# A change to a kernel

A Trainium2 kernel in Tile. Each change is traced through the code before it is run; then its result is given, and at the end why.

## The inputs

From the reference program:

~~~python
kernel_name = 'mk_gps_d1_gnn_r16_424d7e'
~~~

The reference program's inputs, by name, type and shape:

~~~text
x: float32 [3125, 512]
src: int32 [53125]
dst: int32 [53125]
L0_gnn_w_self: float32 [512, 512]
L0_gnn_w_neigh: float32 [512, 512]
L0_gnn_bias: float32 [512]
L0_gnn_gamma: float32 [512]
L0_gnn_beta: float32 [512]
L0_mix_Wq: float32 [512, 512]
L0_mix_Wk: float32 [512, 512]
L0_mix_Wv: float32 [512, 512]
L0_mix_Wo: float32 [512, 512]
L0_mix_omega_q: float32 [64, 64]
L0_mix_omega_k: float32 [64, 64]
L0_ffn_gate_w: float32 [512, 8]
L0_ffn_gate_b: float32 [8]
L0_ffn_w1: float32 [8, 512, 1024]
L0_ffn_b1: float32 [8, 1024]
L0_ffn_w2: float32 [8, 1024, 512]
L0_ffn_b2: float32 [8, 512]
~~~

## The kernel

This version passes the check below. Parts that the changes do not touch are left out, as marked.

~~~python
from contextlib import ExitStack, nullcontext
import concourse.bass as bass
import concourse.tile as tile
from concourse import mybir
from concourse._compat import with_exitstack
from concourse.masks import make_identity
F32 = mybir.dt.float32
F32R = mybir.dt.float32r
F16 = mybir.dt.float16
I32 = mybir.dt.int32
AF = mybir.ActivationFunctionType
OP = mybir.AluOpType
AX = mybir.AxisListType
ET = mybir.EngineType
P = 128
N = 3125
D = 512
NT = 25
# ... lines 19 to 27 stand in the diff
CH = 416
NEP = CH * P
BN = 32
NBK = -(-N // BN)
CB = 5
WIN = CB * P
TABR = NP + P
E, F = 8, 1024
FC = F // P
SL = 256
MAXB = -(-N // SL)
CAP = MAXB * SL
CT = CAP // P
NB = (2 * N + E * (SL - 1)) // SL
ND = NB - E
# ... lines 43 to 47 left out
@with_exitstack
def gps_layer(ctx, tc, x, ed, dstr, first, sorts, src_c, dst_c, wsT, wnT, bias, gamma, beta, wq, wk, wv, wo,
              om_q, om_k, gate_w, gate_b, w1, b1, w2, b2, out):
    nc = tc.nc
    PSUM = bass.MemoryType.PSUM
    consts = ctx.enter_context(tc.tile_pool(name="consts", bufs=1))
# ... lines 54 to 61 stand in the diff
    def rows(ap, t, n=1):
        return ap[t * P:(t + n) * P, :].rearrange("(t p) d -> p t d", p=P)
    def iota(shape, name, pattern, base=0, mult=0, dt=F32, pool=consts):
        t = pool.tile(shape, dt, name=name)
        nc.gpsimd.iota(t, pattern=pattern, base=base, channel_multiplier=mult,
                       allow_small_or_imprecise_dtypes=True)
        return t
    def low(dst, s, hi):
        nc.vector.tensor_sub(dst, s, hi.bitcast(F32))
    def mm3(o, a, b, first=True, last=True):
        (ah, al), (bh, bl) = a, b
        nc.tensor.matmul(o, ah, bh, start=first, stop=False)
        nc.tensor.matmul(o, ah, bl, start=False, stop=False)
        nc.tensor.matmul(o, al, bh, start=False, stop=last)
    ident = consts.tile([P, P], F32, name="ident")
    make_identity(nc, ident)
    eps = consts.tile([P, 1], F32, name="eps")
    nc.vector.memset(eps, LN_EPS)
    ones = consts.tile([P, P], F32, name="ones")
    nc.vector.memset(ones, 1.0)
    one16 = consts.tile([P, 2], F16, name="one16")
    nc.vector.memset(one16, 1.0)
    iot = iota([P, 2 * P], "iot", [[1, 2 * P]])
    diff = iota([P, P], "diff", [[1, P]], mult=-1)
    pair = {}
    for nm, om in (("q", om_q), ("k", om_k)):
        pair[nm] = consts.tile([P, P], F32, name="pair_" + nm)
# ... lines 89 to 102 stand in the diff
    bc = {}
    for name, v, n in (("bias", bias, D), ("gamma", gamma, D), ("beta", beta, D), ("gate_b", gate_b, E)):
        bc[name] = consts.tile([P, n], F32, name="bc_" + name)
        nc.scalar.dma_start(bc[name], v.to_broadcast([P, n]))
    w_g = consts.tile([P, KC, E], F32, name="w_g")
    nc.scalar.dma_start(w_g, gate_w.rearrange("(k p) f -> p k f", p=P))
    win = consts.tile([P, NBK, CB, 2], I32, name="win")
    lg = consts.tile([P, NT, E], F32, name="lg")
    table = consts.tile([P, E * CT], F32, name="table")
    run = consts.tile([P, E], F32, name="run")
    nc.vector.memset(run, 0.0)
    table_i = consts.tile([P, E * CT], I32, name="table_i")
    plan = consts.tile([P, ND, 2], I32, name="plan")
# ... lines 116 to 127 stand in the diff
        nc.scalar.activation(rs[:, :n], mv[:, :n, 1], AF.Sqrt, bias=eps)
        nc.vector.reciprocal(rs[:, :n], rs[:, :n])
        nc.vector.scalar_tensor_tensor(of[:, :n], mv[:, :n, 0], -1.0, rs[:, :n], op0=OP.mult, op1=OP.mult)
        return rs, of
    def normed(dst, s, st, i=0):
        rs, of = st
# ... lines 134 to 152 stand in the diff
        return hi, lo
    bad_i = small.tile([1, 2], I32, name="bad_i", bufs=1)
# ... lines 155 to 161 stand in the diff
        nc.vector.tensor_copy(headf, heads)
        ds = wide("ds", I32)[:, :CH + 1]
        nc.scalar.dma_start(ds, sorts)
        df = wide("df")[:, :CH + 1]
        nc.vector.tensor_copy(df, ds)
# ... lines 167 to 169 left out
        nc.vector.scalar_tensor_tensor(junk, df[:, 1:], 0.0, df[:, :CH], op0=OP.add, op1=OP.is_lt, accum_out=bad)
        starts = []
        for u in range(2):
            edge = iota([NBK, 1], f"edge{u}", [[0, 1]], base=u * BN, mult=BN, pool=xp)
            ch = xp.tile([NBK, 1], F32, name=f"ch{u}")
            nc.vector.tensor_scalar(junk[:NBK], headf, edge, None, op0=OP.is_lt, op1=OP.add, accum_out=ch)
            nc.vector.tensor_scalar(ch, ch, -1.0, 0.0, op0=OP.add, op1=OP.max)
            ci = xp.tile([NBK, 1], I32, name=f"ci{u}")
            nc.vector.tensor_copy(ci, ch)
            pt, pf = [v[:NBK, u * P:(u + 1) * P] for v in (part, partf)]
            nc.gpsimd.indirect_dma_start(out=pt, out_offset=None, in_=dstr[:, :],
                                         in_offset=bass.IndirectOffsetOnAxis(ap=ci[:, 0:1], axis=0))
            nc.vector.tensor_copy(pf, pt)
            inn = xp.tile([NBK, 1], F32, name=f"inn{u}")
            nc.vector.tensor_scalar(junk[:NBK, :P], pf, edge, None, op0=OP.is_lt, op1=OP.add, accum_out=inn)
            st = xp.tile([NBK, 1], F32, name=f"st{u}")
            nc.vector.scalar_tensor_tensor(st, ch, float(P), inn, op0=OP.mult, op1=OP.add)
            starts.append(st)
        full = xp.tile([NBK, 1], F32, name="full")
        nc.vector.tensor_sub(full, starts[1], starts[0])
        nc.vector.tensor_scalar(full, full, float(WIN), None, op0=OP.is_gt)
        nc.vector.tensor_add(bad[:NBK], bad[:NBK], full)
        pb = mm("pb")
        nc.tensor.matmul(pb[:, :2], ones, bad.to_broadcast([P, 2]), start=True, stop=True)
        nc.vector.tensor_copy(bad_i, pb[:1, :2])
        means = iota([NBK, 1], "means", [[0, 1]], base=NEP + WIN, mult=WIN, pool=xp)
        nc.vector.tensor_sub(means, means, starts[0])
        nc.vector.scalar_tensor_tensor(means, pb[:NBK, :1], 0.0, means, op0=OP.is_gt, op1=OP.mult)
        nc.vector.tensor_add(lo_i, means, starts[0])
# ... lines 199 to 222 stand in the diff
            zero = stream.tile([P, D], F32, name="zero", tag="s")
            nc.vector.memset(zero, 0.0)
            for r in range(0, TABR, P):
                nc.sync.dma_start(tab[r:r + P, :], zero)
            before = ep.tile([P, P], F32, name="before")
            nc.vector.tensor_scalar(before, diff, 0.0, None, op0=OP.is_lt)
            spare = iota([P, 1], "spare", [[0, 1]], base=NP, mult=1, pool=ep)
            count = mm("count")
            for c in range(CH):
# ... lines 232 to 236 left out
                nc.sync.dma_start(drow, dstr[c:c + 1, :].to_broadcast([P, P]))
                dc = ep.tile([P, 1], F32, name="dc")
                nc.vector.tensor_copy(dc, dst)
                same = ep.tile([P, P], F16, name="same")
                nc.vector.tensor_scalar(same, drow, dc, None, op0=OP.is_equal)
                junk = ep.tile([P, P], F32, name="junk")
                seen = ep.tile([P, 1], F32, name="seen")
                nc.vector.scalar_tensor_tensor(junk, drow, dc, before, op0=OP.is_equal, op1=OP.mult,
# ... lines 245 to 247 left out
                nc.vector.scalar_tensor_tensor(to, seen, 0.0, to, op0=OP.is_gt, op1=OP.mult)
# ... lines 249 to 256 left out
                nc.vector.tensor_scalar(hi_f, hi_f, 1.0 / P, None, op0=OP.mult)
                oh_l = ep.tile([P, P], F16, name="oh_l")
                nc.vector.tensor_scalar(oh_l, iot[:, :P], lo_f, None, op0=OP.is_equal)
                oh_h = ep.tile([P, NT], F16, name="oh_h")
                nc.vector.tensor_scalar(oh_h, iot[:, :NT], hi_f, None, op0=OP.is_equal)
                got = stream.tile([P, 2 * D], F16, name="got", tag="s")
                nc.gpsimd.indirect_dma_start(
                    out=got, out_offset=None, in_=xh_d[:, :],
                    in_offset=bass.IndirectOffsetOnAxis(ap=src[:, 0:1], axis=0))
                pr = mm("pr")
                nc.tensor.matmul(pr, same, got[:, :D], start=True, stop=False)
                nc.tensor.matmul(pr, same, got[:, D:], start=False, stop=True)
                nc.tensor.matmul(count[:, :NT], oh_l, oh_h, start=(c == 0), stop=(c == CH - 1))
                sums = stream.tile([P, D], F32, name="sums", tag="s")
                nc.scalar.copy(sums, pr)
                nc.gpsimd.indirect_dma_start(
                    out=tab[:, :], out_offset=bass.IndirectOffsetOnAxis(ap=row[:, 0:1], axis=0),
                    in_=sums, in_offset=None, compute_op=OP.add)
            rc = ep.tile([P, NT], F32, name="rcs")
            nc.vector.tensor_scalar(rc, count[:, :NT], 1.0, None, op0=OP.max)
            nc.vector.reciprocal(rc, rc)
            for t in range(NT):
                av = stream.tile([P, D], F32, name="avg", tag="s")
                nc.sync.dma_start(av, tab[t * P:(t + 1) * P, :])
                nc.vector.tensor_scalar(av, av, rc[:, t:t + 1], None, op0=OP.mult)
                rb = stream.tile([P, 2 * D], F16, name="rb2", tag="s")
# ... lines 283 to 510 stand in the diff
    after = routep.tile([P, P], F32, name="after")
    nc.vector.tensor_scalar(after, diff, 0.0, None, op0=OP.is_gt)
    tokf = iota([P, NT], "tokf", [[P, NT]], mult=1, pool=routep)
    real = routep.tile([P, NT], F32, name="real")
    nc.vector.tensor_scalar(real, tokf, float(N), None, op0=OP.is_lt)
    tok1 = routep.tile([P, NT], F32, name="tok1")
    nc.vector.scalar_tensor_tensor(tok1, tokf, 1.0, real, op0=OP.add, op1=OP.mult)
    ebase = iota([P, E], "ebase", [[CAP, E]], pool=routep)
    routed = []
    def route(t0, n):
        rp = routep
        ts = slice(t0, t0 + n)
        def tl(shape, name, dt=F32):
            return rp.tile([P, RB * shape], dt, name=name, bufs=1)[:, :n * shape]
# ... lines 525 to 530 left out
        nc.vector.tensor_tensor(gt4, L[:, :, None, :].to_broadcast(shape4), L[:, :, :, None].to_broadcast(shape4), op=OP.is_gt)
        nc.vector.tensor_tensor(eq4, L[:, :, None, :].to_broadcast(shape4), L[:, :, :, None].to_broadcast(shape4), op=OP.is_equal)
        nc.vector.tensor_mul(eq4, eq4, lower[:, None, :, :].to_broadcast(shape4))
        nc.vector.tensor_add(gt, gt, eq)
        rank = v3(tl(E, "rank"))
        nc.vector.tensor_reduce(rank, gt4, AX.X, OP.add)
        realb = real[:, ts, None].to_broadcast([P, n, E])
        tmp = v3(tl(E, "rtmp"))
# ... lines 539 to 571 left out
        nc.vector.tensor_scalar(key, pos, float(SL), float(E), op0=OP.is_ge, op1=OP.mult)
# ... lines 573 to 580 left out
        rec = rp.tile([P, RB, 8], F32, name="rec", bufs=2)
        nc.vector.memset(rec[:, :n, :], 0.0)
        nc.vector.tensor_copy(rec[:, :n, TOK], tokf[:, ts])
        slot = [tl(1, "slot0"), tl(1, "slot1")]
        for i, (fg, fe) in enumerate(((GLO, ELO), (GHI, EHI))):
            for o, s in ((rec[:, :n, fg], ge), (rec[:, :n, fe], iot[:, None, :E].to_broadcast([P, n, E])), (slot[i], pos)):
                nc.vector.tensor_mul(tmp, lh[i], s)
                nc.vector.tensor_reduce(o, tmp, AX.X, OP.add)
        nc.vector.scalar_tensor_tensor(rec[:, :n, PLO], rec[:, :n, ELO], -float(CAP), slot[0], op0=OP.mult, op1=OP.add)
        nc.sync.dma_start(rows(xr_d, t0, n)[:, :, D:], rec[:, :n, :])
        pT = mm("pT")
        for i in range(2):
# ... lines 593 to 598 left out
            nc.vector.tensor_scalar(col, col, 1.0 / P, None, op0=OP.mult)
            for j in range(n):
                ohl = rp.tile([P, P], F32R, name="ohl", bufs=2)
                nc.vector.tensor_scalar(ohl, iot[:, :P], lane[:, j:j + 1], None, op0=OP.is_equal)
                tv = rp.tile([P, 2 * P], F32R, name="tv", bufs=2)
                nc.vector.tensor_scalar(tv, iot, col[:, j:j + 1], tok1[:, t0 + j:t0 + j + 1], op0=OP.is_equal, op1=OP.mult)
                nc.tensor.matmul(pT[:, :2 * P], ohl, tv, start=(i == 0 and j == 0), stop=(i == 1 and j == n - 1))
        if routed:
            nc.vector.tensor_add(table, table, pT[:, :E * CT])
# ... lines 608 to 631 stand in the diff
    nc.vector.tensor_tensor(need, run[:, :, None].to_broadcast([P, E, MAXB - 1]), need, op=OP.is_gt)
    nx = routep.tile([P, E], F32, name="nx")
    nc.vector.tensor_reduce(nx, need, AX.X, OP.add)
    ends = routep.tile([P, E], F32, name="ends")
    nc.vector.tensor_copy(ends[:, 0:1], nx[:, 0:1])
# ... lines 637 to 639 left out
    nc.gpsimd.iota(past, pattern=[[1, ND], [0, E - 1]], base=0, channel_multiplier=0,
                   allow_small_or_imprecise_dtypes=True)
    shape = [P, ND, E - 1]
    nc.vector.tensor_tensor(past, past, ends[:, None, :E - 1].to_broadcast(shape), op=OP.is_ge)
    nc.gpsimd.iota(eid[:, :E], pattern=[[1, E]], base=0, channel_multiplier=0,
                   allow_small_or_imprecise_dtypes=True)
    nc.vector.tensor_reduce(eid[:, E:], past, AX.X, OP.add)
    nc.vector.tensor_mul(past, past, nx[:, None, :E - 1].to_broadcast(shape))
    ej = routep.tile([P, ND], F32, name="ej")
    nc.vector.tensor_reduce(ej, past, AX.X, OP.add)
    nc.vector.tensor_sub(ej, iota([P, ND], "nth", [[1, ND]], base=1, pool=routep), ej)
# ... lines 651 to 653 left out
    nc.vector.tensor_scalar(pl3[:, :, 1], eid[:, E:], float(CT), None, op0=OP.mult)
    nc.vector.scalar_tensor_tensor(pl3[:, :, 1], ej, float(SL // P), pl3[:, :, 1], op0=OP.mult, op1=OP.add)
    nc.vector.memset(later[:, 0:1], float((E - 1) * SL))
    nc.vector.tensor_scalar(later[:, 1:], ends[:, :E - 1], float(SL), float((E - 1) * SL), op0=OP.mult, op1=OP.add)
# ... lines 658 to 661 left out
    main.close()
    with tc.tile_pool(name="ffn", bufs=2) as fp, tc.tile_pool(name="ps4", bufs=2, space=PSUM) as ps:
        pace = []
        def block(b):
            if b < E:
                we, c1_s, c2_s = slice(b, b + 1), slice(b, b + 1), slice(b, b + 1)
                tk = table_i[:, b * CT:b * CT + 2]
            else:
# ... lines 670 to 672 left out
                we = bass.ds(e, 1)
                tk = fp.tile([P, 2], I32, name="tk")
                nc.sync.dma_start(tk, t_d[:, bass.ds(tcol, 2)])
            tf = fp.tile([P, 2], F32, name="tf")
            nc.vector.tensor_copy(tf, tk)
            ti = fp.tile([P, 2], I32, name="ti")
            nc.vector.tensor_scalar(ti, tf, -1.0, 0.0, op0=OP.add, op1=OP.max)
            xb = fp.tile([P, 2, XW], F32, name="xb")
            for s in range(2):
                nc.gpsimd.indirect_dma_start(out=xb[:, s, :], out_offset=None, in_=xr_d[:, :],
# ... lines 683 to 689 stand in the diff
                hi = fp.tile([P, 1024], F32R, name="wt_hi", bufs=10)
                lo = fp.tile([P, 1024], F32R, name="wt_lo", bufs=10)
                a = src.shape[1]
                load = nc.sync.dma_start(raw.rearrange("p (a b) -> p a b", a=a), src)
                nc.scalar.copy(hi, raw)
                low(lo, raw, hi)
                pace.append(load)
                return [u.rearrange("p (a b) -> p a b", a=a) for u in (hi, lo)]
            a1 = [piece(w1[we].rearrange("o (k p) f -> p (o k) f", p=P)[:, :, i * 256:(i + 1) * 256])
                  for i in range(FC // 2)]
            xh = fp.tile([P, KC, SL], F32R, name="xh")
            xl = fp.tile([P, KC, SL], F32R, name="xl")
            for k in range(0, KC, 2):
                pt = ps.tile([P, 2, SL], F32, name="pte")
                for u in range(2):
                    for s in range(2):
                        nc.tensor.transpose(pt[:, u, s * P:(s + 1) * P], xb[:, s, (k + u) * P:(k + u + 1) * P], ident)
                nc.scalar.copy(xh[:, k:k + 2, :], pt)
                low(xl[:, k:k + 2, :], pt, xh[:, k:k + 2, :])
            rc = xb[:, :, D:]
            v = fp.tile([P, 8, 2], F32, name="v")
            me = eid[:, b:b + 1]
            nc.vector.tensor_scalar(v[:, 0, :], rc[:, :, ELO], me, None, op0=OP.is_equal)
            nc.vector.tensor_scalar(v[:, 1, :], rc[:, :, EHI], me, None, op0=OP.is_equal)
            at = fp.tile([P, 2, E], F32, name="at")
            nc.vector.tensor_tensor(at, iot[:, None, :E].to_broadcast([P, 2, E]),
# ... lines 716 to 732 left out
            z = fp.tile([P, 2, D], F32, name="z")
            for s in range(2):
                nc.gpsimd.indirect_dma_start(out=z[:, s, :], out_offset=None, in_=z_d[:NP + b * SL, :],
                                             in_offset=bass.IndirectOffsetOnAxis(ap=zi[:, s:s + 1], axis=0))
            hh = fp.tile([P, FC, SL], F32R, name="hh")
            hl = fp.tile([P, FC, SL], F32R, name="hl")
            for f in range(0, FC, 2):
                ph = ps.tile([P, 2, SL], F32, name="phe")
                h = fp.tile([P, 2, SL], F32, name="he")
                wh, wl = a1[f // 2]
                for u in range(2):
                    for k in range(KC):
                        sl = slice(u * P, (u + 1) * P)
                        mm3(ph[:, u, :], (wh[:, k, sl], wl[:, k, sl]), (xh[:, k, :], xl[:, k, :]), k == 0, k == KC - 1)
                    nc.scalar.activation(h[:, u, :], ph[:, u, :], AF.Relu, bias=c1[:, f + u:f + u + 1])
                nc.scalar.copy(hh[:, f:f + 2, :], h)
                low(hl[:, f:f + 2, :], h, hh[:, f:f + 2, :])
            py = [ps.tile([P, D], F32, name=f"pye{s}") for s in range(2)]
            for i in range(FC // 2):
                wh, wl = piece(w2[we].rearrange("o (k p) f -> p (o k) f", p=P)[:, 2 * i:2 * i + 2, :])
                for u in range(2):
                    f = 2 * i + u
                    for s in range(2):
                        sl = slice(s * P, (s + 1) * P)
                        mm3(py[s], (hh[:, f, sl], hl[:, f, sl]), (wh[:, u, :], wl[:, u, :]), f == 0, f == FC - 1)
            y = fp.tile([P, 2, D], F32, name="y")
# ... lines 759 to 765 stand in the diff
        for b in range(E + SURE):
            block(b)
        left = nc.values_load(more[0:1, 0:1], min_val=0, max_val=ND)
        for b0 in range(E + SURE, NB, 2):
            with tc.If(left > b0 - E):
# ... lines 771 to 776 stand in the diff
    from concourse.bass_utils import run_bass_kernel_spmd
    def given(name):
        return np.asarray(inputs[name])
    x = np.zeros((NP, D), np.float32)
    x[:N] = given("x")
    ed = np.zeros((NEP + WIN + NBK * WIN, 2), np.int32)
    ed[:, 1] = NP - 1
    own = ed[NEP + WIN:].reshape(NBK, WIN, 2)[:, :BN]
    own[:, :, 1] = np.arange(NBK * BN).reshape(NBK, BN)
# ... lines 786 to 790 left out
    arrays = {
# ... lines 792 to 794 left out
        "first": dst[:, 0][None],
# ... lines 796 to 798 left out
        "wsT": given(pre + "gnn_w_self").T,
        "wnT": given(pre + "gnn_w_neigh").T,
        "bias": given(pre + "gnn_bias")[None],
# ... lines 802 to 818 left out
    args = [nc.dram_tensor(n, a.shape, mybir.dt.from_np(a.dtype), kind="ExternalInput").ap()
# ... lines 820 to 824 left out
~~~

## The check

Each version is built for the chip and then run in the instruction-level simulator with its race detector on. The run must end, and the outputs must be finite and agree with the reference within bounds. A version can fail by a data race, a semaphore race, a deadlock, NaN or inf, wrong values, a read of memory that it has not written, or a refusal by the build. The simulator fills memory that was never written with NaN and refuses most reads of bytes that still belong to an earlier tile. Tile gives a tile its slot at its first write; tiles of one tag take their slots in the order in which the code first writes them, while other ready work may be reordered; a deadlock over slots is found when the kernel is built. The race detector takes semaphore waits and drains, with what follows from them, as order. Queue order serves between TensorE's matmuls and transposes, except in the row-tile case below; on another engine it does not order a compute instruction's write after an earlier compute instruction's read, whatever the distance. It also counts as data races, when nothing orders them, two engines on one PSUM bank and 32-partition quadrant, reads included; two matmuls from different row tiles of one tiling mode into one bank and quadrant; and two Pool instructions in which different Q7 cores both read or both write the same 16 partitions, the cores being counted from each operand's start partition. A wait on an engine's compute instruction covers its earlier compute instructions. Most reads of SBUF or PSUM bytes last written under another tensor's name are refused, padding included.

## Change 1, to the kernel above

~~~diff
--- before.py
+++ after.py
@@ -19,9 +19,8 @@
 NP = NT * P
 LAST = N - (NT - 1) * P
 KC = D // P
-SIZES = [3] * 7 + [2] * 2
-GROUPS = [(sum(SIZES[:g]), n) for g, n in enumerate(SIZES)]
-GT = max(SIZES)
+GT = 4
+GROUPS = [(g, min(GT, NT - g)) for g in range(0, NT, GT)]
 H, HD = 8, 64
 W = 2 * (HD + 1)
 NE = 53125
@@ -54,8 +53,6 @@
     dram = ctx.enter_context(tc.tile_pool(name="dram", bufs=1, space=bass.MemoryType.DRAM))
     xh_d = dram.tile([NP, 2 * D], F16, name="xh_d")
     tab = dram.tile([TABR, D], F32, name="tab")
-    ag_d = dram.tile([NP, D], F32, name="ag_d")
-    hs_d = dram.tile([NP, D], F32, name="hs_d")
     xr_d = dram.tile([NP, XW], F32, name="xr_d")
     z_d = dram.tile([NP + NB * SL, D], F32, name="z_d")
     t_d = dram.tile([P, E * CT], I32, name="t_d")
@@ -89,14 +86,10 @@
         nc.vector.memset(pair[nm], 0.0)
         for s in range(2):
             nc.sync.dma_start(pair[nm][s * HD:(s + 1) * HD, s * HD:(s + 1) * HD], om)
-    head2 = consts.tile([P, 2], F32, name="head2")
-    nc.vector.memset(head2, 0.0)
-    for s in range(2):
-        nc.vector.memset(head2[s * HD:(s + 1) * HD, s:s + 1], 1.0)
     kv = consts.tile([P, H // 2, W], F32, name="kv")
     nc.vector.memset(kv, 0.0)
     vas = []
-    for i in range(4):
+    for i in range(3):
         va = consts.tile([P, H, HD + 1], F32, name=f"va{i}")
         nc.vector.memset(va[:, :, HD:], 1.0)
         vas.append(va)
@@ -116,12 +109,11 @@
     eid = consts.tile([P, NB], F32, name="eid")
     later = consts.tile([P, E], F32, name="later")
     more = consts.tile([P, 2], I32, name="more")
-    def norm_stats(pool, srcs, tag):
+    def norm_stats(pool, srcs, tag, keep=None):
         n = len(srcs)
         st = pool.tile([P, GT, 6], F32, name="st" + tag, bufs=2)
         mv = pool.tile([P, GT, 2], F32, name="mv" + tag, bufs=2)
-        rs = pool.tile([P, GT], F32, name="rs" + tag, bufs=2)
-        of = pool.tile([P, GT], F32, name="of" + tag, bufs=2)
+        rs, of = keep or [pool.tile([P, GT], F32, name=nm + tag, bufs=2) for nm in ("rs", "of")]
         for i, s in enumerate(srcs):
             nc.vector.bn_stats(st[:, i, :], s)
             nc.vector.bn_aggr(mv[:, i, :], st[:, i, :])
@@ -134,19 +126,17 @@
         nc.scalar.activation(dst, s, AF.Identity, scale=rs[:, i:i + 1], bias=of[:, i:i + 1])
     main = ExitStack()
     ps = main.enter_context(tc.tile_pool(name="ps", bufs=1, space=PSUM))
-    big = main.enter_context(tc.tile_pool(name="big", bufs=len(GROUPS) + 1))
-    stream = main.enter_context(tc.tile_pool(name="stream", bufs=9))
+    wp = main.enter_context(tc.tile_pool(name="wp", bufs=4))
+    stream = main.enter_context(tc.tile_pool(name="stream", bufs=NS))
     small = main.enter_context(tc.tile_pool(name="small", bufs=2))
+    gp = main.enter_context(tc.tile_pool(name="gnn", bufs=2))
     def mm(name="mm"):
         return ps.tile([P, D], F32, name=name, tag="mm", bufs=5)
-    phase1 = ExitStack()
-    wp = phase1.enter_context(tc.tile_pool(name="wp", bufs=4))
-    fp = phase1.enter_context(tc.tile_pool(name="feat", bufs=2))
-    def weight(pool, ap):
-        hi = pool.tile([P, KC, D], F32R, name="w_hi", tag="hi")
-        lo = pool.tile([P, KC, D], F32R, name="w_lo", tag="lo")
+    def weight(ap):
+        hi = wp.tile([P, KC, D], F32R, name="w_hi", tag="hi")
+        lo = wp.tile([P, KC, D], F32R, name="w_lo", tag="lo")
         for k in range(KC):
-            raw = pool.tile([P, D], F32, name="w_raw", tag="raw", bufs=2)
+            raw = wp.tile([P, D], F32, name="w_raw", tag="raw", bufs=2)
             nc.sync.dma_start(raw, ap[k * P:(k + 1) * P, :])
             nc.scalar.copy(hi[:, k, :], raw)
             low(lo[:, k, :], raw, hi[:, k, :])
@@ -155,7 +145,7 @@
     lo_i = small.tile([NBK, 1], I32, name="lo_i", bufs=1)
     with tc.tile_pool(name="find", bufs=1) as xp:
         def wide(name, dt=F32):
-            return stream.tile([P, D], dt, name=name, tag="s")
+            return gp.tile([P, D], dt, name=name, tag="av", bufs=AGG)
         heads = wide("heads", I32)[:NBK, :CH]
         nc.scalar.dma_start(heads, first.to_broadcast([NBK, CH]))
         headf = wide("headf")[:NBK, :CH]
@@ -199,24 +189,28 @@
     def window(b):
         o = nc.values_load(lo_i[b:b + 1, 0:1], engines=[ET.SP], min_val=0, max_val=NEP + NBK * WIN)
         nc.sync.dma_start(win[:, b], ed[bass.ds(o, WIN), :].rearrange("(p c) t -> p c t", c=CB))
-    xn = {}
+    xns = {}
     ws = {}
+    rs0 = consts.tile([P, NT], F32, name="rs0")
+    of0 = consts.tile([P, NT], F32, name="of0")
     for g, (t0, n) in enumerate(GROUPS):
         xt = []
         for i in range(n):
             xt.append(stream.tile([P, D], F32, name="xt", tag="s"))
             nc.sync.dma_start(xt[i], x[(t0 + i) * P:(t0 + i + 1) * P, :])
-        st = norm_stats(small, xt, "0")
-        xn[g] = big.tile([P, GT, D], F32, name="xn", tag="big")
+        st = norm_stats(small, xt, "0", (rs0[:, t0:t0 + n], of0[:, t0:t0 + n]))
         for i in range(n):
             t = t0 + i
-            normed(xn[g][:, i, :], xt[i], st, i)
+            xn = gp.tile([P, D], F32, name="xn", bufs=3) if t < EARLY else gp.tile([P, D], F32, name="h")
+            normed(xn, xt[i], st, i)
+            if t < EARLY:
+                xns[t] = xn
             rb = stream.tile([P, 2 * D], F16, name="rb", tag="s")
-            nc.scalar.copy(rb[:, :D], xn[g][:, i, :])
-            nc.vector.tensor_sub(rb[:, D:], xn[g][:, i, :], rb[:, :D])
+            nc.scalar.copy(rb[:, :D], xn)
+            nc.vector.tensor_sub(rb[:, D:], xn, rb[:, :D])
             nc.scalar.dma_start(xh_d[t * P:(t + 1) * P, :], rb)
-        if g < 4:
-            ws["vkqs"[g]] = weight(wp, (wv, wk, wq, wsT)[g])
+        if g < 2:
+            ws["vk"[g]] = weight((wv, wk)[g])
     cnt = ps.tile([P, NT], F32, name="cnt")
     def any_edges():
         with tc.tile_pool(name="edge", bufs=1) as ep:
@@ -283,228 +277,227 @@
                 nc.scalar.copy(rb[:, :D], av)
                 nc.vector.tensor_sub(rb[:, D:], av, rb[:, :D])
                 nc.sync.dma_start(xh_d[t * P:(t + 1) * P, :], rb)
-    phi = {}
-    def group1(g):
-        t0, n = GROUPS[g]
-        w = n * P
-        hi, lo = [], []
+    blk = iota([P, NBK], "blk", [[BN, NBK]])
+    aggs = {}
+    def edge_steps():
+        for t in range(NT):
+            nb = min(4, NBK - 4 * t)
+            r = nb * BN
+            bs = slice(4 * t, 4 * t + nb)
+            dl = small.tile([P, CB, 4], F32, name="dl")
+            nc.vector.tensor_copy(dl[:, :, :nb], win[:, bs, :, 1].rearrange("p b c -> p c b"))
+            nc.vector.tensor_sub(dl[:, :, :nb], dl[:, :, :nb], blk[:, None, bs].to_broadcast([P, CB, nb]))
+            oh = small.tile([P, CB, 4, BN], F16, name="oh")
+            shape = [P, CB, nb, BN]
+            nc.vector.tensor_tensor(oh[:, :, :nb, :], iot[:, None, None, :BN].to_broadcast(shape),
+                                    dl[:, :, :nb, None].to_broadcast(shape), op=OP.is_equal)
+            pa = ps.tile([P, D], F32, name="pagg", bufs=2)
+            for c in range(CB):
+                got = []
+                for j in range(nb):
+                    got.append(stream.tile([P, 2 * D], F16, name="got", tag="s"))
+                    nc.gpsimd.indirect_dma_start(
+                        out=got[j], out_offset=None, in_=xh_d[:, :],
+                        in_offset=bass.IndirectOffsetOnAxis(ap=win[:, 4 * t + j, c, 0:1], axis=0))
+                for half in range(2):
+                    for j in range(nb):
+                        nc.tensor.matmul(pa[j * BN:(j + 1) * BN, :], oh[:, c, j, :],
+                                         got[j][:, half * D:(half + 1) * D],
+                                         start=(c == 0 and half == 0), stop=(c == CB - 1 and half == 1),
+                                         skip_group_check=True)
+                if c == CB - 1:
+                    for u in range(CB):
+                        nc.tensor.matmul(cnt[:r, t:t + 1], oh[:, u, :nb, :].rearrange("p b n -> p (b n)"), one16[:, :1],
+                                         start=(u == 0), stop=(u == CB - 1))
+                    rc = small.tile([P, 1], F32, name="rc")
+                    nc.vector.tensor_scalar(rc[:r], cnt[:r, t:t + 1], 1.0, None, op0=OP.max)
+                    nc.vector.reciprocal(rc[:r], rc[:r])
+                    av = aggs[t] = gp.tile([P, D], F32, name="av", tag="av", bufs=AGG)
+                    if r < P:
+                        nc.vector.memset(av, 0.0)
+                    nc.scalar.activation(av[:r], pa[:r], AF.Copy, scale=rc[:r])
+                yield t
+    steps = edge_steps()
+    clock = [0.0, 0.0, -1]
+    def spend(us):
+        clock[0] += us
+        while clock[1] and clock[0] >= clock[1] and len(aggs) < AGG:
+            clock[0] -= clock[1]
+            clock[2] = next(steps, NT)
+    def turned(s, name, scale=None):
+        pt = mm("pt_" + name)
         for k in range(KC):
-            pt = mm("pt")
-            for i in range(n):
-                nc.tensor.transpose(pt[:, i * P:(i + 1) * P], xn[g][:, i, k * P:(k + 1) * P], ident)
-            hi.append(fp.tile([P, GT * P], F32R, name="xT_hi", bufs=KC))
-            lo.append(fp.tile([P, GT * P], F32R, name="xT_lo", bufs=KC))
-            nc.scalar.copy(hi[k][:, :w], pt[:, :w])
-            low(lo[k][:, :w], pt[:, :w], hi[k][:, :w])
-        del xn[g]
-        phi[g] = big.tile([P, GT, D], F32, name="phi", tag="big")
-        vts, fks = {}, {}
-        def V(i):
-            pv = mm("pv")
-            sl = slice(i * P, (i + 1) * P)
-            for k in range(KC):
-                mm3(pv, (hi[k][:, sl], lo[k][:, sl]), [u[:, k, :] for u in ws["v"]], k == 0, k == KC - 1)
-            nc.scalar.copy(vas[(t0 + i) % len(vas)][:, :, :HD], pv.rearrange("p (h d) -> p h d", h=H))
-        def S(i):
-            pv = mm("phs")
-            sl = slice(i * P, (i + 1) * P)
-            for k in range(KC):
-                mm3(pv, (hi[k][:, sl], lo[k][:, sl]), [u[:, k, :] for u in ws["s"]], k == 0, k == KC - 1)
-            hs = fp.tile([P, D], F32, name="hs", bufs=1)
-            nc.vector.tensor_add(hs, pv, bc["bias"])
-            nc.sync.dma_start(hs_d[(t0 + i) * P:(t0 + i + 1) * P, :], hs)
-        def proj(what, m):
-            pv = mm("p" + what)[:, :w]
+            nc.tensor.transpose(pt[:, k * P:(k + 1) * P], s[:, k * P:(k + 1) * P], ident)
+        spend(0.44)
+        if name in ("q", "r"):
+            o = gp.tile([P, D], F32, name="turn", bufs=3)
+            nc.scalar.copy(o, pt)
+            return o
+        hi = gp.tile([P, D], F32R, name=name + "_hi", bufs=HB[name])
+        lo = gp.tile([P, D], F32R, name=name + "_lo", bufs=HB[name])
+        nc.scalar.copy(hi, pt)
+        low(lo, pt, hi)
+        return hi, lo
+    def times(o, s, w, first=True, last=True):
+        for k in range(KC):
+            sl = slice(k * P, (k + 1) * P)
+            mm3(o, (s[0][:, sl], s[1][:, sl]), (w[0][:, k, :], w[1][:, k, :]), first and k == 0, last and k == KC - 1)
+            spend(0.648)
+    xTs, nat, tur, fea = {}, {}, {}, {}
+    def node(t, load):
+        if t in xns:
+            xn = xns.pop(t)
+        else:
+            xt = load(t)
+            xn = gp.tile([P, D], F32, name="xn", bufs=3)
+            normed(xn, xt, (rs0, of0), t)
+        xTs[t] = turned(xn, "x")
+    def loaded(t):
+        xt = gp.tile([P, D], F32, name="x_t", bufs=3)
+        nc.sync.dma_start(xt, x[t * P:(t + 1) * P, :])
+        return xt
+    def values(t):
+        pv = mm("pv")
+        times(pv, xTs[t], ws["v"])
+        nc.scalar.copy(vas[t % len(vas)][:, :, :HD], pv.rearrange("p (h d) -> p h d", h=H))
+    def vectors(t, what):
+        pv = mm("p" + what)
+        times(pv, xTs[t], ws[what])
+        v = gp.tile([P, D], F32, name="vec")
+        sq = gp.tile([P, D], F32, name="sq")
+        nc.scalar.mul(v, pv, HD ** -0.5)
+        nc.scalar.activation(sq, v, AF.Square)
+        nk = gp.tile([P, H], F32, name="nk", bufs=3)
+        nc.vector.tensor_reduce(nk, sq.rearrange("p (h d) -> p h d", h=H), AX.X, OP.add)
+        nc.vector.tensor_scalar(nk, nk, 1e-16, -0.5, op0=OP.max, op1=OP.mult)
+        nc.scalar.activation(nk, nk, AF.Exp)
+        nc.vector.tensor_scalar(nk, nk, 1e-8, None, op0=OP.max)
+        nat[t, what] = v, nk
+    def turn_vectors(t, what):
+        v, nk = nat.pop((t, what))
+        tur[t, what] = turned(v, "q"), nk
+    def features(t, what):
+        vT, nk = tur.pop((t, what))
+        pf = mm("pf")
+        for m in range(KC):
             sl = slice(m * P, (m + 1) * P)
-            for k in range(KC):
-                mm3(pv, [u[:, k, sl] for u in ws[what]], (hi[k][:, :w], lo[k][:, :w]), k == 0, k == KC - 1)
-            vT = fp.tile([P, GT * P], F32, name="vT")
-            v2 = fp.tile([P, GT * P], F32, name="v2")
-            nc.scalar.mul(vT[:, :w], pv, HD ** -0.5)
-            nc.scalar.activation(v2[:, :w], pv, AF.Square, scale=HD ** -0.5)
-            vts[what, m] = vT, v2
-        def feats(what, m):
-            vT, v2 = vts.pop((what, m))
-            pf = mm("pf")
-            for i in range(n):
-                nc.tensor.matmul(pf[:, i * P:(i + 1) * P], vT[:, i * P:(i + 1) * P], pair[what], start=True, stop=True)
-            for i in range(n):
-                nc.tensor.matmul(pf[:, w + 2 * i:w + 2 * i + 2], v2[:, i * P:(i + 1) * P], head2, start=True, stop=True)
-            nk = fp.tile([P, 2 * GT], F32, name="nk")
-            nc.vector.tensor_scalar(nk[:, :2 * n], pf[:, w:w + 2 * n], 1e-16, -0.5, op0=OP.max, op1=OP.mult)
-            f = fp.tile([P, GT, P], F32, name="f")
-            nc.vector.tensor_scalar(f[:, :n, :], pf[:, :w].rearrange("p (i d) -> p i d", d=P), 50.0, None, op0=OP.min)
-            nc.scalar.activation(nk[:, :2 * n], nk[:, :2 * n], AF.Exp)
-            nc.scalar.activation(f[:, :n, :], f[:, :n, :], AF.Exp)
-            nc.vector.tensor_scalar(nk[:, :2 * n], nk[:, :2 * n], 1e-8, None, op0=OP.max)
-            o = f[:, :n, :] if what == "k" else phi[g][:, :n, m * P:(m + 1) * P]
-            for s in range(2):
-                sl = slice(s * HD, (s + 1) * HD)
-                nc.vector.tensor_mul(o[:, :, sl], f[:, :n, sl],
-                                     nk[:, :2 * n].rearrange("p (i s) -> p i s", s=2)[:, :, s:s + 1].to_broadcast([P, n, HD]))
-            fks[m] = f
-        def sums(m):
-            f = fks.pop(m)
-            pkv = mm("pkv")
-            for i in range(n):
-                t = t0 + i
-                r = P if t < NT - 1 else LAST
-                nc.tensor.matmul(pkv[:, :W], f[:r, i, :], vas[t % len(vas)][:r, 2 * m:2 * m + 2, :],
-                                 start=(i == 0), stop=(i == n - 1))
-            nc.vector.tensor_add(kv[:, m, :], kv[:, m, :], pkv[:, :W])
-        steps = [(V, i) for i in range(n)]
-        steps += [(proj, "k", 0), (proj, "k", 1), (feats, "k", 0), (proj, "k", 2), (feats, "k", 1), (sums, 0),
-                  (proj, "k", 3), (feats, "k", 2), (sums, 1), (proj, "q", 0), (feats, "k", 3), (sums, 2),
-                  (proj, "q", 1), (feats, "q", 0), (sums, 3), (proj, "q", 2), (feats, "q", 1),
-                  (proj, "q", 3), (feats, "q", 2), (S, 0), (feats, "q", 3)] + [(S, i) for i in range(1, n)]
-        for fn, *args in steps:
-            fn(*args)
-    blk = iota([P, NBK], "blk", [[BN, NBK]])
-    def edges(t):
-        nb = min(4, NBK - 4 * t)
-        r = nb * BN
-        bs = slice(4 * t, 4 * t + nb)
-        dl = small.tile([P, 4, CB], F32, name="dl")
-        nc.vector.tensor_copy(dl[:, :nb], win[:, bs, :, 1])
-        nc.vector.tensor_sub(dl[:, :nb], dl[:, :nb], blk[:, bs, None].to_broadcast([P, nb, CB]))
-        oh = small.tile([P, 4 * CB, BN], F16, name="oh")
-        nc.vector.tensor_tensor(oh[:, :nb * CB], iot[:, None, :BN].to_broadcast([P, nb * CB, BN]),
-                                dl[:, :nb].rearrange("p b c -> p (b c)")[:, :, None].to_broadcast([P, nb * CB, BN]),
-                                op=OP.is_equal)
-        pa = ps.tile([P, D], F32, name="pagg", bufs=2)
-        for c in range(CB):
-            got = []
-            for j in range(nb):
-                got.append(stream.tile([P, 2 * D], F16, name="got", tag="s"))
-                nc.gpsimd.indirect_dma_start(
-                    out=got[j], out_offset=None, in_=xh_d[:, :],
-                    in_offset=bass.IndirectOffsetOnAxis(ap=win[:, 4 * t + j, c, 0:1], axis=0))
-            for half in range(2):
-                for j in range(nb):
-                    nc.tensor.matmul(pa[j * BN:(j + 1) * BN, :], oh[:, j * CB + c, :],
-                                     got[j][:, half * D:(half + 1) * D],
-                                     start=(c == 0 and half == 0), stop=(c == CB - 1 and half == 1),
-                                     skip_group_check=True)
-            for j in range(nb):
-                nc.tensor.matmul(cnt[j * BN:(j + 1) * BN, t:t + 1], oh[:, j * CB + c, :], one16[:, :1],
-                                 start=(c == 0), stop=(c == CB - 1), skip_group_check=True)
-        rc = small.tile([P, 1], F32, name="rc")
-        nc.vector.tensor_scalar(rc[:r], cnt[:r, t:t + 1], 1.0, None, op0=OP.max)
-        nc.vector.reciprocal(rc[:r], rc[:r])
-        av = small.tile([P, D], F32, name="av")
-        nc.scalar.activation(av[:r], pa[:r], AF.Copy, scale=rc[:r])
-        nc.scalar.dma_start(ag_d[t * P:t * P + r, :], av[:r])
+            nc.tensor.matmul(pf[:, sl], vT[:, sl], pair[what], start=True, stop=True)
+        spend(0.87)
+        f = gp.tile([P, D], F32, name="f")
+        nc.vector.tensor_scalar(f, pf, 50.0, None, op0=OP.min)
+        nc.scalar.activation(f, f, AF.Exp)
+        fh = f.rearrange("p (h d) -> p h d", h=H)
+        nc.vector.tensor_mul(fh, fh, nk[:, :, None].to_broadcast([P, H, HD]))
+        fea[t] = f
+    def sums(t):
+        f = fea.pop(t)
+        r = P if t < NT - 1 else LAST
+        for a in range(0, H // 2, 2):
+            pkv = mm("pkv")[:, :2 * W].rearrange("p (b d) -> p b d", b=2)
+            for m in range(2):
+                nc.tensor.matmul(pkv[:, m, :], f[:r, (a + m) * P:(a + m + 1) * P],
+                                 vas[t % len(vas)][:r, 2 * (a + m):2 * (a + m) + 2, :], start=True, stop=True)
+            nc.vector.tensor_add(kv[:, a:a + 2, :], kv[:, a:a + 2, :], pkv)
+        spend(0.9)
+    def keys(s):
+        if s < NT:
+            values(s)
+        if 0 <= s - 1 < NT:
+            turn_vectors(s - 1, "k")
+        if s + 1 < NT:
+            node(s + 1, loaded)
+        if s < NT:
+            vectors(s, "k")
+        if 0 <= s - 1 < NT:
+            features(s - 1, "k")
+        if 0 <= s - 2 < NT:
+            sums(s - 2)
+            del xTs[s - 2]
     for b in range(12):
         window(b)
-    group1(0)
+    node(0, loaded)
+    for i in range(EARLY - 1):
+        keys(i)
     hit = nc.values_load(bad_i[0:1, 0:1], min_val=0, max_val=NEP + NBK)
     with tc.If(hit > 0):
         any_edges()
     for b in range(12, NBK):
         window(b)
-    done = 0
-    for g in range(1, len(GROUPS)):
-        for _ in range(2 if g > 1 else 1):
-            edges(done)
-            done += 1
-        group1(g)
-    phase1.close()
-    wp = main.enter_context(tc.tile_pool(name="wp2", bufs=2))
-    gp = main.enter_context(tc.tile_pool(name="gnn", bufs=2))
+    ws["q"], ws["s"] = weight(wq), weight(wsT)
+    clock[1] = PACE[0]
+    for i in range(EARLY - 1, NT + 2):
+        keys(i)
     k1 = gp.tile([P, D], F32, name="k1", bufs=1)
-    w_n = weight(wp, wnT)
-    w_m = wp.tile([P, KC, D], F32R, name="m_hi", tag="hi"), wp.tile([P, KC, D], F32R, name="m_lo", tag="lo")
-    for a in range(H // 2):
-        kvm = gp.tile([P, P], F32, name="kvm")
-        nc.vector.memset(kvm, 0.0)
-        kd = gp.tile([P, P], F32, name="kd")
-        for s in range(2):
-            sl = slice(s * HD, (s + 1) * HD)
-            nc.vector.tensor_copy(kvm[sl, sl], kv[sl, a, s * (HD + 1):s * (HD + 1) + HD])
-            o = s * (HD + 1) + HD
-            nc.vector.tensor_scalar(kd[sl, :], ident[sl, :], kv[sl, a, o:o + 1], None, op0=OP.mult)
-        pk = mm("pk1")
-        nc.tensor.matmul(pk[:, :P], ones, kd, start=True, stop=True)
-        nc.vector.tensor_copy(k1[:, a * P:(a + 1) * P], pk[:, :P])
-        pt = mm("pkt")
-        nc.tensor.transpose(pt[:, :P], kvm, ident)
-        kvt = gp.tile([P, P], F32, name="kvt")
-        nc.scalar.copy(kvt, pt[:, :P])
-        wr = wp.tile([P, D], F32, name="w_raw", tag="raw", bufs=2)
-        nc.sync.dma_start(wr, wo[a * P:(a + 1) * P, :])
-        pm = mm("pm")
-        nc.tensor.matmul(pm, kvt, wr, start=True, stop=True)
-        nc.scalar.copy(w_m[0][:, a, :], pm)
-        low(w_m[1][:, a, :], pm, w_m[0][:, a, :])
-    mixed, fronts = {}, {}
-    def halves(s, name):
-        pt = mm("pt_" + name)
-        for k in range(KC):
-            nc.tensor.transpose(pt[:, k * P:(k + 1) * P], s[:, k * P:(k + 1) * P], ident)
-        hi = gp.tile([P, D], F32R, name=name + "_hi")
-        lo = gp.tile([P, D], F32R, name=name + "_lo")
-        nc.scalar.copy(hi, pt)
-        low(lo, pt, hi)
-        return hi, lo
-    def times(o, s, w):
-        for k in range(KC):
-            sl = slice(k * P, (k + 1) * P)
-            mm3(o, (s[0][:, sl], s[1][:, sl]), (w[0][:, k, :], w[1][:, k, :]), k == 0, k == KC - 1)
-    where = {t0 + i: (g, i) for g, (t0, n) in enumerate(GROUPS) for i in range(n)}
-    def mix0(t):
-        g, i = where[t]
-        f = phi[g][:, i, :]
-        fh = f.rearrange("p (h d) -> p h d", h=H)
-        tmp = gp.tile([P, D], F32, name="tmp", bufs=1)
+    ws["n"] = weight(wnT)
+    ws["m"] = w_m = wp.tile([P, KC, D], F32R, name="m_hi", tag="hi"), wp.tile([P, KC, D], F32R, name="m_lo", tag="lo")
+    def fold():
+        for a in range(H // 2):
+            kvm = small.tile([P, P], F32, name="kvm")
+            nc.vector.memset(kvm, 0.0)
+            kd = small.tile([P, P], F32, name="kd")
+            for s in range(2):
+                sl = slice(s * HD, (s + 1) * HD)
+                nc.vector.tensor_copy(kvm[sl, sl], kv[sl, a, s * (HD + 1):s * (HD + 1) + HD])
+                o = s * (HD + 1) + HD
+                nc.vector.tensor_scalar(kd[sl, :], ident[sl, :], kv[sl, a, o:o + 1], None, op0=OP.mult)
+            pk = mm("pk1")
+            nc.tensor.matmul(pk[:, :P], ones, kd, start=True, stop=True)
+            nc.vector.tensor_copy(k1[:, a * P:(a + 1) * P], pk[:, :P])
+            pt = mm("pkt")
+            nc.tensor.transpose(pt[:, :P], kvm, ident)
+            kvt = small.tile([P, P], F32, name="kvt")
+            nc.scalar.copy(kvt, pt[:, :P])
+            wr = wp.tile([P, D], F32, name="w_raw", tag="raw", bufs=2)
+            nc.sync.dma_start(wr, wo[a * P:(a + 1) * P, :])
+            pm = mm("pm")
+            nc.tensor.matmul(pm, kvt, wr, start=True, stop=True)
+            nc.scalar.copy(w_m[0][:, a, :], pm)
+            low(w_m[1][:, a, :], pm, w_m[0][:, a, :])
+    xts, agT, phT, mixed, xrs = {}, {}, {}, {}, {}
+    def kept(t):
+        xts[t] = loaded(t)
+        return xts[t]
+    def weigh(t):
+        f = fea.pop(t)
+        tmp = gp.tile([P, D], F32, name="sq")
         nc.vector.tensor_mul(tmp, f, k1)
         den = gp.tile([P, H], F32, name="den")
         nc.vector.tensor_reduce(den, tmp.rearrange("p (h d) -> p h d", h=H), AX.X, OP.add)
         nc.vector.reciprocal(den, den)
-        nc.vector.tensor_mul(tmp.rearrange("p (h d) -> p h d", h=H), fh, den[:, :, None].to_broadcast([P, H, HD]))
-        mixed[t] = halves(tmp, "ph")
-    def mix1(t):
-        x_t = gp.tile([P, D], F32, name="x_t")
-        nc.sync.dma_start(x_t, x[t * P:(t + 1) * P, :])
+        fh = f.rearrange("p (h d) -> p h d", h=H)
+        nc.vector.tensor_mul(fh, fh, den[:, :, None].to_broadcast([P, H, HD]))
+        fea[t] = f
+    def mix(t):
         po = mm("po")
-        times(po, mixed.pop(t), w_m)
-        nc.vector.tensor_add(x_t, po, x_t)
-        mixed[t] = x_t
-    def gnn0(t):
-        ag = gp.tile([P, D], F32, name="ag")
-        r = min(P, NBK * BN - t * P)
-        if r < P:
-            nc.vector.memset(ag, 0.0)
-        nc.sync.dma_start(ag[:r], ag_d[t * P:t * P + r, :])
-        fronts[t] = halves(ag, "ag")
-    def gnn1(t):
-        hs = gp.tile([P, D], F32, name="hs2")
-        nc.sync.dma_start(hs, hs_d[t * P:(t + 1) * P, :])
+        times(po, phT.pop(t), ws["m"])
+        xi = xts.pop(t)
+        nc.vector.tensor_add(xi, po, xi)
+        mixed[t] = xi
+    def graph(t):
         ph = mm("ph")
-        times(ph, fronts.pop(t), w_n)
+        times(ph, xTs.pop(t), ws["s"], last=False)
+        times(ph, agT.pop(t), ws["n"], first=False)
         h = gp.tile([P, D], F32, name="h")
-        nc.vector.tensor_add(h, ph, hs)
+        nc.vector.tensor_add(h, ph, bc["bias"])
         normed(h, h, norm_stats(small, [h], "1"))
         nc.vector.tensor_mul(h, h, bc["gamma"])
         nc.vector.tensor_add(h, h, bc["beta"])
-        xi = mixed.pop(t)
+        mixed[t] = h, mixed[t]
+    def total(t):
+        h, xi = mixed.pop(t)
         nc.vector.scalar_tensor_tensor(xi, h, 0.0, xi, op0=OP.max, op1=OP.add)
         nc.sync.dma_start(z_d[t * P:(t + 1) * P, :], xi)
-        xr = gp.tile([P, D], F32, name="xr")
+        xr = xrs[t] = gp.tile([P, D], F32, name="xr")
         normed(xr, xi, norm_stats(small, [xi], "2"))
         nc.sync.dma_start(xr_d[t * P:(t + 1) * P, :D], xr)
-        fronts[t] = xr
-    def gnn2(t):
-        xr = fronts.pop(t)
-        pt = mm("pt_r")
-        for k in range(KC):
-            nc.tensor.transpose(pt[:, k * P:(k + 1) * P], xr[:, k * P:(k + 1) * P], ident)
-        rT = gp.tile([P, D], F32, name="rT", bufs=1)
-        nc.scalar.copy(rT, pt)
+    def logits(t):
+        rT = turned(xrs.pop(t), "r")
         pl = mm("pl")
         for k in range(KC):
             nc.tensor.matmul(pl[:, :E], rT[:, k * P:(k + 1) * P], w_g[:, k, :], start=(k == 0), stop=(k == KC - 1))
+        spend(0.85)
         nc.vector.tensor_add(lg[:, t, :], pl[:, :E], bc["gate_b"])
-    RB = 6
+    RB = 5
     routep = main.enter_context(tc.tile_pool(name="route", bufs=1))
     lower = iota([P, E, E], "lower", [[-1, E], [1, E]], pool=routep)
     nc.vector.tensor_scalar(lower, lower, 0.0, None, op0=OP.is_lt)
@@ -608,24 +601,34 @@
         else:
             nc.vector.tensor_copy(table, pT[:, :E * CT])
         routed.append(t0)
-    batches = {5: (0, 6), 11: (6, 6), 17: (12, 6), 22: (18, 5), 24: (23, 2)}
-    for t in range(NT + 2):
-        if t < NT:
-            if done <= t:
-                edges(done)
-                done += 1
-            if done < NT and t % 2 == 0:
-                edges(done)
-                done += 1
-            mix0(t)
-            gnn0(t)
-        if 1 <= t <= NT:
-            mix1(t - 1)
-            gnn1(t - 1)
-        if t >= 2:
-            gnn2(t - 2)
-            if t - 2 in batches:
-                route(*batches[t - 2])
+    batches = {4: (0, 5), 9: (5, 5), 14: (10, 5), 19: (15, 5), 22: (20, 3), 24: (23, 2)}
+    clock[1] = PACE[1]
+    node(0, kept)
+    for s in range(NT + 3):
+        if s < NT:
+            vectors(s, "q")
+        if s == 0:
+            fold()
+        if 0 <= s - 1 < NT:
+            phT[s - 1] = turned(fea.pop(s - 1), "p")
+            while s - 1 not in aggs:
+                clock[2] = next(steps, NT)
+            agT[s - 1] = turned(aggs.pop(s - 1), "a")
+        if s < NT:
+            turn_vectors(s, "q")
+        if s + 1 < NT:
+            node(s + 1, kept)
+        if 0 <= s - 2 < NT:
+            logits(s - 2)
+            if s - 2 in batches:
+                route(*batches[s - 2])
+        if s < NT:
+            features(s, "q")
+            weigh(s)
+        if 0 <= s - 1 < NT:
+            mix(s - 1)
+            graph(s - 1)
+            total(s - 1)
     need = routep.tile([P, E, MAXB - 1], F32, name="need")
     nc.gpsimd.iota(need, pattern=[[0, E], [SL, MAXB - 1]], base=SL, channel_multiplier=0,
                    allow_small_or_imprecise_dtypes=True)
@@ -683,7 +686,7 @@
                                              in_offset=bass.IndirectOffsetOnAxis(ap=ti[:, s:s + 1], axis=0))
             c1 = fp.tile([P, FC], F32, name="c1")
             nc.sync.dma_start(c1, b1[we].rearrange("o p k -> p (o k)"))
-            c2 = fp.tile([P, D], F32, name="c2", bufs=1)
+            c2 = fp.tile([P, D], F32, name="c2")
             nc.sync.dma_start(c2, b2[we, :].to_broadcast([P, D]))
             def piece(src):
                 raw = fp.tile([P, 1024], F32, name="raw", bufs=4)
@@ -759,7 +762,7 @@
             for s in range(2):
                 nc.vector.tensor_add(y[:, s, :], py[s], c2)
                 nc.vector.scalar_tensor_tensor(y[:, s, :], y[:, s, :], v[:, 2, s:s + 1], z[:, s, :], op0=OP.mult, op1=OP.add)
-            nc.sync.dma_start(z_d[NP + b * SL:NP + (b + 1) * SL, :].rearrange("(s p) d -> p s d", p=P), y)
+            nc.gpsimd.dma_start(z_d[NP + b * SL:NP + (b + 1) * SL, :].rearrange("(s p) d -> p s d", p=P), y)
             for s in range(2):
                 nc.gpsimd.indirect_dma_start(out=out[:, :], out_offset=bass.IndirectOffsetOnAxis(ap=oi[:, s:s + 1], axis=0),
                                              in_=y[:, s, :], in_offset=None, bounds_check=N - 1, oob_is_err=False)
@@ -771,6 +774,11 @@
                 pace.clear()
                 for b in range(b0, min(b0 + 2, NB)):
                     block(b)
+NS = 9
+EARLY = 3
+AGG = 9
+HB = {"x": 3, "a": 1, "p": 1}
+PACE = [4.2, 4.5]
 def kernel(**inputs):
     import numpy as np
     import concourse.bacc as bacc
~~~

### Trace

1. The hunks in order.
- GT becomes 4, with seven groups.
- `ag_d`, `hs_d` and `head2` go, and `vas` drops to 3.
- `norm_stats` gains `keep`.
- `big`, `phase1`, `feat` and `wp2` go; `wp` and `gnn` span all of `main`. `wide` moves to tag `av`.
- `rs0`, `of0` and `xns` appear; two weights load early.
- `group1` and `edges` become `edge_steps`, `spend`, `turned`, `keys` and others.
- `fold`, `mix`, `graph`, `total` and `logits` replace the second phase.
- RB becomes 5, with new batches.
- In the FFN `c2` gets two slots and the `z_d` store moves to gpsimd. Constants are added at module level.

2. Statistics. `GROUPS` is (0,4),(4,4),...,(24,1). `rs0[:, t0:t0+n]` is filled through `rs[:, :n]`, at most 4 wide, and all 25 columns are written before any `node` reads `rs0`. The tuple is truthy, so `keep or [...]` picks it. Each group draws 4 `xt` and then 4 `rb` from 9 stream slots; each `rb` ends with its DMA.

3. Early tiles. Do the three held `xn` block a ring? t=0,1,2 take the 3 slots of `xn`; t≥3 uses the two slots of `h`, each finished by its casts. `node(0)`, `node(1)` and `node(2)` pop them without allocating. The fourth `xn` is `node(3)` in `keys(2)`, after `xn0` was transposed. No cycle.

4. `find` tiles: heads, headf, ds, df, part, partf and junk are named in the printed uses, 7 against 9 slots of `av`. The tile shape is unchanged. Lines 167 to 169 are left out, but the rename does not alter them. No `aggs` tile exists yet.

5. Phase one rings. At `keys(s)`, `values(s)` writes `vas[s%3]`. s=0 writes 0, s=1 writes 1, s=2 writes 2 and then `sums(0)` reads 0; s=3 writes 0 again, after that read. The ones column is never overwritten. `f`: `features(s-1)` allocates while `fea[s-2]` lives, two of two, then `sums(s-2)` frees one. `vec`: `turn_vectors(s-1)` comes before `vectors(s)`. `nk`: three slots, at most two live. At s=26, `sums(24)` reads `f[:53]` and `vas[0][:53]`.

6. `sums` PSUM. Each `pkv` holds 2×130=260 fp32, inside one 512-column bank. The second `start=True` clears bits for the first half, but the PSUM page of the Trainium skill says bits are cleared, not data, and neither half accumulates further. Both matmuls have the same row span. The Vector add takes one PSUM input.

7. Banks: `mm` 5, `pagg` 2, `cnt` 1, total 8. Can `spend` in the middle of a `times` accumulation disturb it? The inserted matmuls go to `pagg` and `cnt`, other banks, so their `start` clears nothing of the open group.

8. Edge step t=0: nb=4, r=128. `oh[:, c, j, :]` is 32 columns at offset c*128+j*32; `dl` is [P,CB,nb], matching the rearranged `win`. The comparison has three free dims, as `gt4` has. Each j writes its own quadrant, with `start` only at c=0, half=0. `cnt` runs five matmuls in a row on M=128, u=0 starting and u=4 stopping; `oh[:, u, :nb, :]` merges contiguously. t=24: nb=min(4,98-96)=2, r=64, `pa[:64]` and `cnt[:64]` are written and only those are read; `av` is memset whole before its first 64 rows are written. So the full transpose reads written bytes.

9. Pacing. May `av` overflow? `spend` requires `len(aggs) < 9`. After `aggs.pop(s-1)`, `turned` emits its four transposes before `spend(0.44)`; so a ninth later tile only waits for emitted reads. `while s-1 not in aggs` runs with `aggs` empty, since the generator yields in order. After exhaustion `next(steps, NT)` returns while the clock still falls, so Python terminates. The generator never calls `spend`, so it is not re-entered. All windows are emitted before `clock[1]` becomes nonzero.

10. Weights. Four slots: v, k, q, s. `weight(wnT)` takes v's slot after `values(24)`; `m_hi` and `m_lo` take k's, after the last `vectors(24,"k")`. `fold` writes all four chunks of `w_m` and all of `k1` at s=0, before `weigh(0)` and `mix(0)`. `kv` is complete because `keys` ended.

11. Phase two rings at step s=10: `x_t` holds 9, 10 and 11, and 9 is released by `total(9)` before step 11 loads 12: three of three. x halves 9, 10 and 11: three. `p` and `a` halves have one slot, made and consumed in the same step. `xr` 8 goes in `logits(8)` before `total(9)` makes 9. `f` 9 is transposed before `features(10)`. Last: s=25 handles `mix(24)`, s=26 `logits(24)` and the final route.

12. Values. `graph` opens with `first` at k=0 of the self product and stops at k=3 of the neighbour product, one group, then bias. The norm is summed from `(pv*HD**-0.5)**2`, as `head2` did. `pair` is applied to transposed fp32 blocks. Head scaling with `nk[:, :, None]` covers 8×64. `weigh` divides by the same denominator.

13. Route batches: 0-4, 5-9, 10-14, 15-19, 20-22, 23-24 cover all 25 tiles, each after its last logits; the maximum is RB=5.

14. Space, shared phase, per partition. `wp`: 8×8192+2×2048=69632. `stream`: 18432. `gnn` in 2048-byte tiles: av 9, xn 3, h 2, turn 3, x halves 6, a and p halves 4, x_t 3, vec 2, sq 2, f 2, k1 1, xr 2, so 39 tiles, 79872 bytes, plus small `nk` and `den`. Sum 167936. The old phase held big 61440, stream 18432, wp 69632, feat about 23500 and `av` 4096, about 177100, with the edge pool on top. The new one adds 3072 for `kvm`, `kd`, `kvt` and keeps the route pool, near 10 KiB by its printed shapes, while consts lose about 1.8 KiB. The levels are close; left-out route tiles prevent an exact total. With consts near 24 KiB and small near 6 KiB, the estimate is about 205 KiB against 208 usable.

15. FFN: `c2` adds 2048 bytes, the dropped `va` returns 2080 and `rs0`/`of0` take 200, so a change of a few hundred bytes. The `z_d` store is a plain fp32 SBUF to DRAM copy, legal on the Pool queue. The DMA page of the Trainium skill says a shared queue does not order dependent DMAs; the later `z_d` read names the same DRAM tile, so the generated completion wait orders it.

16. Forecast: no fault found that is certain. The riskiest new access is the reuse of `av` slots by paced edge steps, closed by `len(aggs) < AGG` and the transposes preceding `spend`. The residual risk is SBUF space in the merged phase.

Verdict before the run: it passes the check (chance of passing: 80 in 100).

### Result

The version passed the check.

## Why change 1 passed

A near version deadlocked:

~~~text
DeadlockException: Deadlock detected!
Tile rec_27779 (needed by I-27780, InstMemset from kernel.py::575) is waiting for a slot of tag 'rec' (without tag= or offset=, a tile's tag is its name) of pool 'route' (bufs=2); all of that tag's slots are held by rec_24565, rec_26167.
Tile x_t_23045 (needed by I-23046, InstDMACopy from kernel.py::357) is waiting for a slot of tag 'x_t' (without tag= or offset=, a tile's tag is its name) of pool 'gnn' (bufs=2); all of that tag's slots are held by x_t_22784, x_t_22940.
[cut]
~~~

From that version to this one (the hunks that bear on the fault; 7 others are left out):

~~~diff
--- before.py
+++ after.py
@@ -322,5 +322,5 @@
     def spend(us):
         clock[0] += us
-        while clock[1] and clock[0] >= clock[1]:
+        while clock[1] and clock[0] >= clock[1] and len(aggs) < AGG:
             clock[0] -= clock[1]
             clock[2] = next(steps, NT)
@@ -354,5 +354,5 @@
         xTs[t] = turned(xn, "x")
     def loaded(t):
-        xt = gp.tile([P, D], F32, name="x_t")
+        xt = gp.tile([P, D], F32, name="x_t", bufs=3)
         nc.sync.dma_start(xt, x[t * P:(t + 1) * P, :])
         return xt
~~~

The tightest place is the load order of phase two. Step s runs `node(s + 1, kept)` before `mix(s - 1)` and `total(s - 1)`. So x tiles s-1, s and s+1 are live together, and `bufs=3` in `loaded` gives each a slot. `total(s - 1)` makes the last accesses to the oldest before the next step's load.

The near version has two slots. Its message shows `x_t_23045` waiting while `x_t_22784` and `x_t_22940` hold both; likely these are tiles 2, 0 and 1. Tile 0 is freed only through `mix(0)` and `total(0)`. `mix(0)` needs `po`, an `mm` tile first written after the `pt_x` of `node(2)`. That `pt_x` needs the normed tile 2, which needs the blocked load. The rule is the stated one that tiles of one tag are first written in code order. The wait on `rec_27779` is likely downstream, since routing needs later logits.

The near version also lacked `len(aggs) < AGG`, so `spend` could ask for an `av` slot whose reader was not yet written. The printed message does not name `av`, so that risk alone is not run. In the passing version the bound holds, and `turned` issues the popped tile's transposes before its `spend(0.44)`.

On a chip. No chip run of this version is shown, and a pass in the simulator leaves that open.

The trace in hindsight. The forecast was right. Step 11 decided it: it counts tiles 9, 10 and 11 in three `x_t` slots and puts the release in `total(9)`, ahead of the load of 12. Step 9 rightly closes the `av` ring. Step 2 is false in "Each group draws 4 `xt` and then 4 `rb`": the last group is (24,1) and draws one of each. Step 4 rested on left-out lines for part, partf and junk. Step 14 rested on estimates for the consts, small and route pools. The pass settles the doubt over SBUF space.

To carry over. When a loop is software-pipelined and a load for step s+1 is written before the last use of tile s-1, count the live tiles of that tag at the load. Then check whether the releasing work needs a slot of another tag that is queued behind the blocked load.
